# A change to a kernel

A Trainium2 kernel in raw Bass. Each change is traced through the code before it is run; then its result is given, and at the end why.

## The inputs

The reference program's inputs, by name, type and shape:

~~~text
L0_attn_x: float32 [1, 8192, 512]
L0_attn_W_in: float32 [2048, 512]
L0_attn_W_conv: float32 [1024, 1, 4]
L0_attn_W_xproj: float32 [64, 1024]
L0_attn_W_dt: float32 [1024, 32]
L0_attn_b_dt: float32 [1024]
L0_attn_A_log: float32 [1024, 16]
L0_attn_D: float32 [1024]
L0_attn_W_out: float32 [512, 1024]
L0_ffn_w_gate: float32 [1408, 512]
L0_ffn_w_up: float32 [1408, 512]
L0_ffn_w_down: float32 [512, 1408]
L0_c: float32 [1, 512]
L0_wmod: float32 [512, 3072]
~~~

## The kernel

This version passes the check below. Parts that the changes do not touch are left out, as marked.

~~~python
from contextlib import ExitStack
import concourse.bass as bass
from concourse import mybir
P = 128
F32 = mybir.dt.float32
F32R = mybir.dt.float32r
I32 = mybir.dt.int32
ALU = mybir.AluOpType
ACT = mybir.ActivationFunctionType
AX = mybir.AxisListType
LN_EPS = 1e-5
TILES = 4
T = TILES * P
SLOTS = 8
BC_RING = 4
WIN_RING = 4
# ... lines 17 to 22 stand in the diff
PART_AT = (54, 56, 58, 60)
PART_OUT_AT = (56, 58, 60, 62)
PART_BANK = (0, 1, 0, 1)
PART_ADD_AT = 3
FIRST_Z = {0: (1,), 2: (2,), 3: (3, 4)}
# ... lines 28 to 49 left out
    57: [("z", 1, 1), ("z", 2, 1)], 63: [("z", 3, 1)],
}
ACT_STEPS = {
    0: [("z_out", 3, 0)], 1: [("z_out", 4, 0), ("ln_sum", 0, 1)], 2: [("y_out", 7, -1)],
    3: [("softplus", 1, 0), ("ln_sum", 1, 1), ("ln_sum", 2, 1), ("y_out", 6, -1)],
# ... lines 55 to 70 stand in the diff
    (36, 1): [("gate", 2, 0)], (49, 1): [("gate", 3, 0)], (51, 1): [("gate", 4, 0)], (53, 0): [("gate", 5, 0)],
    (56, 0): [("x_low", 0, 1)],
}
POOL_STEPS = {
    6: [("du", 1, 0)], 13: [("newton", 0, 1)], 21: [("du", 2, 0)], 46: [("du", 3, 0)], 60: [("du", 0, 1)],
}
WIN_ORDER = [("i", j) for j in range(8)] + [("z", j) for j in range(8)]
SP_STEPS = {
    0: [("load_xr", 3, -1), ("load_win", 14, 0)], 1: [("load_xr", 2, -1)], 6: [("load_win", 15, 0)],
    11: [("load_xr", 1, -1)], 14: [("load_win", 0, 1), ("save_x1", 0, -1)], 18: [("load_xr", 0, 0)],
    23: [("load_win", 1, 1)], 27: [("load_win", 2, 1)], 30: [("load_win", 3, 1)], 32: [("save_x1", 2, -1)],
    34: [("load_win", 4, 1), ("save_x1", 1, -1)], 42: [("load_win", 5, 1)], 43: [("load_win", 6, 1)],
    46: [("load_win", 7, 1)], 47: [("load_win", 8, 1)], 50: [("save_x1", 3, -1)],
    52: [("load_win", 9, 1), ("load_win", 10, 1), ("load_win", 11, 1)], 56: [("load_x", 0, 2)], 60: [("save_bc", 0, 1)],
# ... lines 85 to 91 stand in the diff
    def __init__(self, reg, off):
        self.reg, self.off, self.parity = reg, off, off % 2
    def shift(self, d):
        return Chunk(self.reg, self.off + d)
    def at(self, per, add=0):
        assert self.reg is None or per * self.off + add > 0
        return self.place(per, add)
# ... lines 99 to 101 left out
def wait(eng, sem, value):
    if not isinstance(value, int) or value > 0:
        eng.wait_ge(sem, value)
def work_items():
    return [(kind, arg[0] if kind == "o" else arg, shift, BANK[kind, arg[0] if kind == "o" else arg])
            for pos in sorted(PE_STEPS) for kind, arg, shift in PE_STEPS[pos] if not (kind == "o" and arg[1])]
def adaln_block(nc, x, w_in, w_conv, w_x, w_dt, b_dt, a_log, d_skip, w_out, w_gate, w_up, w_down, c_vec, w_mod, out):
    L, DM = x.shape
    NB = w_out.shape[1]
    DI = NB * P
    N = a_log.shape[2]
# ... lines 113 to 116 left out
    PAIRS = NB // 2
# ... lines 118 to 123 left out
        bank = BANK[kind, arg]
# ... lines 125 to 169 left out
    with keep:
        def exists_tile(t):
            return t.reg is not None or 0 <= t.off < L // P
        def sem(name, stack=keep):
            return stack.enter_context(nc.semaphore(name))
        ident = keep.enter_context(nc.sbuf_tensor("ident", [P, P], F32))
        eps = keep.enter_context(nc.sbuf_tensor("eps", [P, 1], F32))
        one = keep.enter_context(nc.sbuf_tensor("one", [P, 1], F32))
# ... lines 178 to 180 left out
        def sb_late(name, shape):
            return late.enter_context(nc.sbuf_tensor(name, shape, F32, side="right"))
# ... lines 183 to 198 left out
        with mamba:
            def sb(name, shape, dt=F32, stack=mamba):
                return stack.enter_context(nc.sbuf_tensor(name, shape, dt))
            diag = sb("diag", [P, NB, TAPS, P])
            wx = sb("wx", [P, NB, 2 * N + R])
            wdt = sb("wdt", [DT_ROWS, DI], F32R)
            dskip = sb("dskip", [P, NB])
            rate = sb("rate", [P, NB, N])
            shift_col = sb("shift_col", [P, KT])
            scale_col = sb("scale_col", [P, KT])
            xc = [sb("xc0", [P, NB, T]), xc1]
# ... lines 210 to 212 left out
            zs = sb("zs", [P, NB, T])
            raw = sb("raw", [P, 2, TAPS - 1 + T])
            halo = sb("halo", [P, NB, TAPS - 1])
            xd = sb("xd", [P, 2, T])
            delta = sb("delta", [P, 2, 2, T])
            du = sb("du", [P, 2, 2, T])
            slot = sb("slot", [P, SLOTS, 2, T])
# ... lines 220 to 225 stand in the diff
            ln_neg = sb("ln_neg", [P, TILES])
            ln_sq = sb("ln_sq", [P, TILES])
            ln_junk = sb("ln_junk", [P, DM])
            ln_r0 = sb("ln_r0", [P, TILES])
# ... lines 230 to 235 left out
            prep_scale = [sb(f"prep_scale{i}", [P, 2 * 2 * T // QB]) for i in range(3)]
            prep_inv = [sb(f"prep_inv{i}", [P, 2 * 2 * T // QB]) for i in range(2)]
            gb_mag = sb("gb_mag", [P, KT])
            def prep_width(g):
                return sum(n * w.shape[1] for w, _, _, n, _ in PREP[g])
# ... lines 241 to 271 left out
            with setup:
# ... lines 273 to 283 left out
                c_loaded, rest_loaded = s("c_loaded"), s("rest_loaded")
# ... lines 285 to 296 left out
                with nc.Block() as block:
# ... lines 298 to 306 left out
                    def _(pool):
# ... lines 308 to 314 left out
                        pool.tensor_tensor(ln_a[:, :], ln_v[:, :], ln_a[:, :], ALU.mult).then_inc(first_newton, 1)
# ... lines 316 to 318 left out
                        pool.tensor_tensor(rstd[:, :], ln_r0[:, :], ln_a[:, :], ALU.mult).then_inc(first_newton, 1)
                        pool.wait_ge(first_newton, 4)
                        pool.tensor_tensor(neg_mr[:, :], ln_neg[:, :], rstd[:, :], ALU.mult).then_inc(first_newton, 1)
                    @block.scalar
                    def _(act):
                        act.wait_ge(c_loaded, 16)
# ... lines 325 to 328 left out
                        for s in range(TILES):
                            act.activation(xt[:, s, :], xt[:, s, :], ACT.Copy, accum_out=ln_total[:, s:s + 1]).then_inc(first_ln, 1)
                        act.wait_ge(first_ln, TILES)
                        act.activation(ln_neg[:, :], ln_total[:, :], ACT.Copy, scale=-1.0 / DM).then_inc(first_ln, 1)
# ... lines 333 to 337 left out
                        act.activation(ln_v[:, :], ln_sq[:, :], ACT.Identity, bias=coef[:, 0:1], scale=-0.5 / DM).then_inc(first_ln, 1)
                        act.activation(ln_a[:, :], ln_sq[:, :], ACT.Ln, bias=eps[:, 0:1], scale=1.0 / DM).then_inc(first_ln, 1)
                        act.wait_ge(first_ln, 2 * TILES + 3)
                        act.activation(ln_r0[:, :], ln_a[:, :], ACT.Exp, scale=-0.5).then_inc(first_ln, 1)
# ... lines 342 to 344 left out
                        act.activation(rate[:, :, :], rate[:, :, :], ACT.Exp).then_inc(a_exp, 1)
                        act.wait_ge(row_done, 1)
                        act.activation(mod_row[:, 0, :], row_ps[0:1, 0, :], ACT.Copy).then_inc(row_copied, 1)
                        act.wait_ge(first_newton, 5)
                        for s in range(TILES):
                            if s == 2:
                                act.wait_ge(row_done, 2)
                                act.activation(mod_row[:, 1, :], row_ps[0:1, 1, :], ACT.Copy).then_inc(row_copied, 1)
# ... lines 353 to 369 left out
                    def _(dve):
# ... lines 371 to 375 left out
                        dve.tensor_scalar(less[:, :], ident[0:DT_ROWS, DT_ROWS - 1:DT_ROWS], -1.0, None, ALU.mult).then_inc(split, 1)
# ... lines 377 to 395 left out
            decays_ps = ps("decays", [P, 2, 2, T])
            decay = [decays_ps[:, k, :, :] for k in range(2)]
            y_ps = [ps(f"y_ps{i}", [P, TILES, P]) for i in range(2)]
            work_ps = [ps(f"work_ps{i}", [P, T]) for i in range(2)]
            bank_ready = [sem(f"bank_ready{i}") for i in range(2)]
            bank_free = [sem(f"bank_free{i}") for i in range(2)]
            b_loaded = [sem(f"b_loaded{i}") for i in range(BC_RING)]
            c_loaded = [sem(f"c_loaded{i}") for i in range(BC_RING)]
            c_row_used = [sem(f"c_row_used{i}") for i in range(BC_RING)]
# ... lines 405 to 407 left out
            wout_loaded, rows_done, rows_out, col_done, col_out, own, mix_row, wout_done, mod_saved = (
                sem("wout_loaded"), sem("rows_done"), sem("rows_out"), sem("col_done"), sem("col_out"),
                sem("own"), sem("mix_row"), sem("wout_done"), sem("mod_saved"))
            prep_scales, prep_scaled, prep_rounding, prep_rounded = (
# ... lines 412 to 418 stand in the diff
            def exists(c):
                return c.reg is not None or 0 <= c.off < CH
            def after_scans(step, c):
                return step in ("o", "residual", "save_x1") and c.reg is None and c.off == CH - 1
            def ahead_of_loop(step, c):
                return step in ("ln_sum", "ln_square", "seed", "newton", "ln_apply") and c.reg is None and c.off == 0
            def steps(table, c, pos):
                return [(step, arg, c.shift(d)) for step, arg, d in table.get(pos, ())
                        if exists(c.shift(d)) and not after_scans(step, c.shift(d)) and not ahead_of_loop(step, c.shift(d))]
# ... lines 428 to 430 left out
            def piece_read(kind, arg, c):
                b = BANK[kind, arg]
                return bank_free[b], uses(kind, arg, c) + 1
            def last_pieces(kind):
                order = [(k, a) for k, a, _, _ in ITEMS if k == kind]
# ... lines 436 to 443 stand in the diff
                return row.unsqueeze(1).to_broadcast((P, 2, T))
            def back(c, v):
                return (v, c) if v >= 0 else (v + UNITS, c.shift(-1))
            def forth(c, v):
                return (v, c) if v < UNITS else (v - UNITS, c.shift(1))
# ... lines 449 to 451 left out
            def ring_loaded(sems, c, u):
                per = UNITS // len(sems)
                return sems[u % len(sems)], c.at(16 * per, 16 * (u // len(sems) + 1))
# ... lines 455 to 458 left out
            with nc.Block() as block:
                @block.sync
                def _(sp):
# ... lines 462 to 474 left out
                    def save_x1(s, c):
                        dst = stored[bass.ds(c.place(T, s * P), P), :]
                        wait(sp, *piece_read("o", s, c))
# ... lines 478 to 492 left out
                    def load_b(u, c):
# ... lines 494 to 497 left out
                        wait(sp, S["ub_ready"], c.at(UNITS, u - BC_RING + 1))
                        sp.dma_start(b_row[:, u % BC_RING, :], src).then_inc(b_loaded[u % BC_RING], 16)
                    def load_c(u, c):
                        src = row(N + u % N, c)
                        v, cc = back(c, u - BC_RING)
                        if exists(cc):
                            wait(sp, *c_done(v, cc))
                        elif u == 0:
                            sp.wait_ge(rows_done, 3)
                        sp.dma_start(c_row[:, u % BC_RING, :], src).then_inc(c_loaded[u % BC_RING], 16)
# ... lines 508 to 548 left out
                def _(pool):
                    def du_of(p, c):
                        wait(pool, S["xc_ready"], c.at(1, 1))
                        for j in (2 * p, 2 * p + 1):
                            wait(pool, *piece_read("d", j, c))
# ... lines 554 to 559 stand in the diff
                            wait(pool, S["ln_chain"], c.at(4, i - 4))
                        wait(pool, S["seed_ready"], c.at(4))
                        chain(pool.tensor_tensor(ln_a[:, :], ln_v[:, :], ln_a[:, :], ALU.mult), 1)
                        chain(pool.tensor_tensor(ln_a[:, :], ln_a[:, :], const[:, :], ALU.add), 2)
                        chain(pool.tensor_tensor(rstd[:, :], ln_r0[:, :], ln_a[:, :], ALU.mult), 3)
                        pool.tensor_tensor(neg_mr[:, :], ln_neg[:, :], rstd[:, :], ALU.mult).then_inc(S["ln_chain"], 1)
                    def prep_mul(g):
                        v = prep_rows(g)[:, 0:prep_width(g)]
                        pool.wait_ge(prep_scales, 5 * g + 4)
                        pool.tensor_tensor(blocks(v), blocks(v), spread(prep_inv[g % 2], prep_width(g) // QB),
                                           ALU.mult).then_inc(prep_scaled, 1)
                    def prep_close(r):
# ... lines 572 to 574 left out
                        pool.tensor_tensor(blocks(v), blocks(v), spread(prep_scale[r % 3], prep_width(r) // QB),
                                           ALU.mult).then_inc(prep_quant, 1)
                        if r in POOL_SAVES:
                            prep_save(pool, r)
                    def prepare():
                        for g in range(LAST):
                            prep_mul(g)
                            if g in WOUT_AT:
# ... lines 583 to 585 left out
                                pool.tensor_tensor(wout[:, j:j + 2, :], wout[:, j:j + 2, :],
                                                   mix_mag.unsqueeze(1).to_broadcast((P, 2, DM)), ALU.mult).then_inc(wout_done, 1)
# ... lines 588 to 591 left out
                    def times_b(u, c):
                        p, n = divmod(u, N)
                        if c.reg is None and c.off == 0 and u in range(0, SLOTS, 2):
                            g = PREP_RING + u // 2
                            pool.wait_ge(prep_saved[g], 16 * len(PREP[g]))
                        wait(pool, S["sum_done"], c.at(UNITS, u - SLOTS + 1))
                        wait(pool, *ring_loaded(b_loaded, c, u))
                        if n == 0:
                            wait(pool, S["u_ready"], c.at(PAIRS, p + 1))
                        pool.tensor_tensor(slot[:, u % SLOTS, :, :], du[:, p % 2, :, :],
# ... lines 602 to 608 stand in the diff
                        for pos in range(UNITS):
                            if exists(c):
                                times_b(pos, c)
                            v, cc = back(c, pos - POOL_LAG)
                            if exists(cc) and v not in DVE_C:
                                times_c(v, cc)
                            for step, arg, cc in steps(POOL_STEPS, c, pos):
# ... lines 616 to 618 left out
                            if c.reg is None and c.off == -1 and pos == PREP_AT:
                                prepare()
                            if c.reg is None and c.off == 0 and pos == 3:
                                prep_close(LAST)
                            if c.reg is None and c.off == CH and pos == PART_ADD_AT:
# ... lines 624 to 627 left out
                    pool.memset(state[:, :, :], 0.0).then_inc(S["cleared"], 1)
# ... lines 629 to 632 left out
                def _(act):
                    def ln_sum(s, c):
                        wait(act, S["x_loaded"], c.at(16))
                        act.activation(xt[:, s, :], xt[:, s, :], ACT.Copy, accum_out=ln_total[:, s:s + 1]).then_inc(S["ln_ready"], 1)
                    def ln_square(s, c):
                        if s == 0:
                            wait(act, S["ln_ready"], c.at(2 * TILES + 1, -TILES - 1))
                            act.activation(ln_neg[:, :], ln_total[:, :], ACT.Copy, scale=-1.0 / DM).then_inc(S["ln_ready"], 1)
# ... lines 641 to 643 left out
                    def seed(_, c):
                        wait(act, S["ln_ready"], c.at(2 * TILES + 1))
                        act.activation(ln_v[:, :], ln_sq[:, :], ACT.Identity, bias=coef[:, 0:1], scale=-0.5 / DM).then_inc(S["seed_ready"], 1)
                        act.activation(ln_a[:, :], ln_sq[:, :], ACT.Ln, bias=eps[:, 0:1], scale=1.0 / DM).then_inc(S["seed_ready"], 1)
                        wait(act, S["seed_ready"], c.at(4, -2))
                        act.activation(ln_r0[:, :], ln_a[:, :], ACT.Exp, scale=-0.5).then_inc(S["seed_ready"], 1)
                        wait(act, S["seed_ready"], c.at(4, -1))
                        act.activation(ln_a[:, :], ln_r0[:, :], ACT.Square).then_inc(S["seed_ready"], 1)
                    def ln_apply(s, c):
                        if s == 0:
                            wait(act, S["ln_chain"], c.at(4))
                        act.activation(xt[:, s, :], xt[:, s, :], ACT.Identity, bias=neg_mr[:, s:s + 1],
                                       scale=rstd[:, s:s + 1]).then_inc(S["xn_ready"], 1)
                    def h_out(k, c):
                        b = BANK["h", k]
                        wait(act, *piece_done("h", k, c))
                        act.activation(h_t[:, k, :], work_ps[b][:, :], ACT.Identity,
                                       bias=shift_col[:, k:k + 1], scale=scale_col[:, k:k + 1]).then_inc(bank_free[b], 1)
                    def in_out(j, c):
# ... lines 663 to 668 left out
                        act.activation(r[:, 0:TAPS - 1], halo[:, j, :], ACT.Copy).then_inc(S["halo_ready"], 1)
# ... lines 670 to 672 left out
                        act.activation(r[:, TAPS - 1:], work_ps[b][:, :], ACT.Copy).then_inc(bank_free[b], 1)
                    def conv_out(j, c):
                        b = BANK["c", j]
                        if j == 0 and c.reg is None and c.off == 1:
                            act.wait_ge(mod_saved, 16)
                            act.wait_ge(wout_done, PAIRS)
# ... lines 679 to 681 left out
                        act.activation(xc[c.parity][:, j, :], work_ps[b][:, :],
                                       ACT.Silu if c.reg is None and c.off == 0 else ACT.Copy).then_inc(bank_free[b], 1)
                    def z_out(j, c):
                        b = BANK["z", j]
                        if c.reg is not None or c.off > 0:
                            wait(act, *piece_read("y", j, c.shift(-1)))
# ... lines 688 to 691 left out
                        act.activation(zs[:, j, :], work_ps[b][:, :], ACT.Copy).then_inc(bank_free[b], 1)
                    def silu_x(_, c):
                        for ka in last_pieces("c").values():
                            wait(act, *piece_read(*ka, c))
# ... lines 696 to 700 left out
                    def silu_z(_, c):
                        for ka in last_pieces("z").values():
                            wait(act, *piece_read(*ka, c))
                        act.activation(zs[:, :, :], zs[:, :, :], ACT.Silu).then_inc(S["zs_ready"], 1)
                        act.preload_act_table_set("natural_log_exp_and_others")
                    def x_out(_, c):
                        b = BANK["x", 0]
                        wait(act, *piece_done("x", 0, c))
                        for i in (1, 2):
                            act.activation(dt_parts[i * R:(i + 1) * R, :], work_ps[b][2 * N:2 * N + R, :], ACT.Copy)
                        if c.reg is not None or c.off > 0:
                            wait(act, S["bc_saved"], c.at(16))
                        act.activation(bc_out[:, :], work_ps[b][0:2 * N, :], ACT.Copy).then_inc(S["bc_ready"], 1)
                    def softplus(p, c):
                        for j in (2 * p, 2 * p + 1):
                            wait(act, *piece_done("d", j, c))
                        wait(act, S["u_ready"], c.at(PAIRS, p - 1))
                        wait(act, S["decay_ready"], c.at(2 * UNITS, 2 * N * (p - 1)))
                        for i in range(2):
# ... lines 720 to 725 stand in the diff
                            wait(act, *piece_read("y", j - 2, c))
                        elif c.reg is not None or c.off > 0:
                            wait(act, *piece_read("y", NB - 2 + j, c.shift(-1)))
                        act.activation(y_t[:, j % 2, :, :], y_ps[j % 2][:, :, :], ACT.Copy).then_inc(yt_ready[j % 2], 1)
                    def part_out(s):
                        act.wait_ge(S["part_done"], s + 1)
                        act.activation(win[:, s, :, :].rearrange("p k q -> p (k q)"), work_ps[PART_BANK[s]][:, :],
                                       ACT.Copy).then_inc(S["part_out"], 1)
                    def residual(s, c):
                        b = BANK["o", s]
                        wait(act, *piece_done("o", s, c))
                        act.activation(xr[:, s, :], work_ps[b][:, :], ACT.Copy).then_inc(bank_free[b], 1)
                    def skip_out(j, c):
                        wait(act, S["xc_ready"], c.at(1, 1))
                        wait(act, S["sum_done"], c.at(UNITS, N * (j // 2 - 1) + 1))
                        act.activation(xd[:, j % 2, :], xc[c.parity][:, j, :], ACT.Copy, scale=dskip[:, j:j + 1]).then_inc(S["xd_ready"], 1)
                    def row_out(i):
# ... lines 743 to 745 left out
                        if name == "gate":
                            act.activation(gate_row, src, ACT.Copy).then_inc(rows_out, 1)
                        elif name == "shift":
                            act.activation(ffn_rows[:, 0, :], src, ACT.Copy).then_inc(rows_out, 1)
                        elif name == "scale":
                            act.activation(ffn_rows[:, 1, :], src, ACT.Identity, bias=one[:, 0:1]).then_inc(rows_out, 1)
                        else:
# ... lines 753 to 768 stand in the diff
                        if u == 0 and i == 0 and c.reg is None and c.off == 0:
# ... lines 770 to 788 stand in the diff
                                if (step, cc.reg, cc.off) == ("z_out", None, 0) and arg in LATE_Z and (step, arg, cc) not in late:
                                    continue
                                HAVE[step](arg, cc)
                                if cc.reg is None and cc.off == 0:
                                    if (step, arg) == last_h_out:
                                        row_out(0)
                                    elif (step, arg) == ("conv_out", 1):
                                        row_out(1)
                                    elif (step, arg) == ("softplus", 0):
                                        row_out(2)
                                    elif (step, arg) == ("z_out", 2):
                                        row_out(3)
                            if c.reg is None and c.off == CH - 1 and pos in PART_OUT_AT:
                                part_out(PART_OUT_AT.index(pos))
                    last_h_out = [(step, arg) for pos in sorted(ACT_STEPS) for step, arg, d in ACT_STEPS[pos] if step == "h_out"][-1]
# ... lines 804 to 807 left out
                def _(dve):
# ... lines 809 to 813 left out
                    def gate(j, c):
# ... lines 815 to 817 left out
                        dve.tensor_tensor(xc[c.parity][:, j, :], work_ps[b][:, :], zs[:, j, :], ALU.mult).then_inc(bank_free[b], 1)
                    def prep_of(g):
# ... lines 820 to 823 left out
                        scale, inv = prep_scale[g % 3][:, 0:nb], prep_inv[g % 2][:, 0:nb]
# ... lines 825 to 833 left out
                        if down:
                            tile = PREP[g][0][2]
                            dve.tensor_scalar(scale, plain, gb_col[:, tile:tile + 1], None, ALU.mult).then_inc(prep_scales, 1)
# ... lines 837 to 849 left out
                    def signed_mix():
# ... lines 851 to 857 left out
                        dve.scalar_tensor_tensor(mix_mag, mix_mag, 0.5, sign, ALU.max, ALU.mult).then_inc(mix_row, 1)
                    def signed_gate():
# ... lines 860 to 864 left out
                        dve.tensor_scalar(gb_mag[:, :], gate, 4.0, None, ALU.mult).then_inc(own, 1)
                        chain(dve.tensor_scalar(sign, gate, 0.0, 0.5, ALU.is_ge, ALU.subtract), 2)
                        chain(dve.scalar_tensor_tensor(gb_mag[:, :], sign, 1.0, gb_mag[:, :], ALU.mult, ALU.mult), 3)
                        dve.scalar_tensor_tensor(gb_col[:, :], gb_mag[:, :], 0.5, sign, ALU.max, ALU.mult).then_inc(col_out, 1)
# ... lines 869 to 877 left out
                                prep_round(g - 1)
                        prep_of(LAST)
                    def prep_between(step, arg):
                        if step == "x_low":
# ... lines 882 to 918 stand in the diff
                                    prep_between(step, arg)
                            if c.reg is None and c.off == -1 and pos == PREP_AT:
                                prepare()
                    dve.tensor_copy(dt_parts[3 * R:, :], one[3 * R:DT_ROWS, :].to_broadcast((2, T))).then_inc(S["cleared"], 1)
# ... lines 923 to 925 left out
                def _(pe):
# ... lines 927 to 936 left out
                    def in_mm(kind):
                        def run(j, c):
                            for b, ka in last_pieces("h").items():
                                if b != BANK[kind, j]:
                                    wait(pe, *piece_read(*ka, c))
# ... lines 942 to 949 left out
                    def conv_mm(j, c):
                        if BANK["c", j] != BANK["i", j]:
                            wait(pe, *piece_read("i", j, c))
# ... lines 953 to 962 left out
                    def dt_mm(j, c):
                        if BANK["x", 0] != BANK["d", j]:
                            wait(pe, *piece_read("x", 0, c))
                        b, dst = take("d", j, c)
                        pe.matmul(dst[:, :], wdt[:, j * P:(j + 1) * P], dt_parts[:, :], start=True, stop=True).then_inc(bank_ready[b], 1)
                    def y_turn(j, c):
                        wait(pe, yt_ready[j % 2], c.at(PAIRS, j // 2 + 1))
# ... lines 970 to 973 left out
                    def part_mm(s, c):
                        b = PART_BANK[s]
                        wait(pe, *piece_read("y", PART_J - 1, c))
# ... lines 977 to 984 left out
                    def proj_mm(arg, c):
                        s, part = arg
                        b = BANK["o", s]
                        if part == 0:
                            if BANK["o", s] != BANK["y", NB - 1]:
                                wait(pe, *piece_read("y", NB - 1, c))
# ... lines 991 to 998 left out
                    def sum_states(u, c):
# ... lines 1000 to 1003 left out
                        if n == 0:
                            wait(pe, S["xd_ready"], c.at(NB, 2 * p + 2))
                            for i in range(2):
                                wait(pe, yt_ready[i], c.at(PAIRS, p))
# ... lines 1008 to 1010 left out
                        wait(pe, *c_done(u, c))
# ... lines 1012 to 1061 left out
        with ffn:
            def sb(name, shape, dt=F32, side=None):
                return ffn.enter_context(nc.sbuf_tensor(name, shape, dt, side=side))
# ... lines 1065 to 1143 left out
            def take_high(act, i):
                piece = pieces[i]
                act.wait_ge(w_turned, i + 1)
                act.activation(target(piece, 0), turn_w[i % 3][:, 0:piece[5], :], ACT.Copy).then_inc(w_hi, 1)
# ... lines 1148 to 1178 left out
            def weights_scalar(act, between):
                for i in range(UPPER):
# ... lines 1181 to 1183 left out
                    for s in range(TILES):
                        if late_before(i) >= LATE_STEPS * (s + 1) > (late_before(i - 1) if i else 0):
                            act.wait_ge(late_done, s + 1)
                            act.activation(xr[:, s, :], late_ps[s][:, :], ACT.Copy).then_inc(late_out, 1)
# ... lines 1188 to 1221 left out
            with nc.Block() as block:
# ... lines 1223 to 1245 left out
                def _(act):
# ... lines 1247 to 1257 left out
                    def seed_row(t, then_silu=True):
                        act.activation(n_half[:, :], n_sq[:, :], ACT.Identity, bias=coef[:, 0:1], scale=-0.5 / DM).then_inc(S["ln_step"], 1)
                        step(act.activation(n_log[:, :], n_sq[:, :], ACT.Ln, bias=eps[:, 0:1], scale=1.0 / DM), t, 5)
                        act.activation(n_r0[:, :], n_log[:, :], ACT.Exp, scale=-0.5).then_inc(S["ln_step"], 1)
# ... lines 1262 to 1269 left out
                    def norm(t):
                        act.activation(hn[:, t.parity, :], xa[:, t.parity, :], ACT.Identity,
                                       bias=n_mr[:, 0:1], scale=n_rstd[:, 0:1]).then_inc(S["xn_ready"], 1)
                    def x_high(t):
                        wait(act, S["x_turned"], t.at(1, 1))
                        act.activation(hx[0][:, :, :], turn_ps[0][:, :, :], ACT.Copy).then_inc(S["x_hi"], 1)
                    def end_hi(i):
# ... lines 1277 to 1281 left out
                        act.activation(end_high[i][0], turn_ps[i][:, 0:TURNS[i][1], :], ACT.Copy).then_inc(S["h_hi"], 1)
# ... lines 1283 to 1287 left out
                    def body(t):
# ... lines 1289 to 1315 left out
                        if exists_tile(before):
                            for i, (k, n) in enumerate(TURNS):
# ... lines 1318 to 1321 left out
                                act.activation(hh[0][:, k:k + n, :], turn_ps[i][:, 0:n, :], ACT.Copy).then_inc(S["h_hi"], 1)
# ... lines 1323 to 1334 left out
                def _(pool):
                    pool.wait_ge(rows_loaded, 32)
                    def body(t):
                        ahead, before = t.shift(2), t.shift(-1)
                        if exists_tile(before) and not closes(before):
# ... lines 1340 to 1343 left out
                            pool.tensor_tensor(blocks(hq[:, :]), blocks(hid[:, before.parity, :]), spread(qinv, HB),
                                               ALU.mult).then_inc(S["hx_ready"], 1)
                        if exists_tile(ahead):
                            h = hn[:, ahead.parity, :]
                            wait(pool, S["xn_ready"], ahead.at(1, 1))
                            pool.tensor_tensor(h, h, scale_row[:, :], ALU.mult).then_inc(S["aff_ready"], 1)
# ... lines 1350 to 1353 left out
                def _(dve):
# ... lines 1355 to 1357 left out
                    def hidden_scales(t):
# ... lines 1359 to 1364 left out
                        dve.tensor_scalar(amax[:, :], qscale[:, :], NUDGE, None, ALU.mult).then_inc(S["hq_chain"], 1)
                        wait(dve, S["hq_chain"], t.at(3, 2))
                        dve.reciprocal(qinv[:, :], amax[:, :]).then_inc(S["hq_chain"], 1)
                    def hidden_round(t):
# ... lines 1369 to 1377 left out
                        dve.tensor_tensor(blocks(hq[:, :]), blocks(hq[:, :]), spread(qscale, HB), ALU.mult).then_inc(S["hs_ready"], 1)
# ... lines 1379 to 1402 left out
                    def product(t, i):
# ... lines 1404 to 1406 left out
                        dve.tensor_tensor(hid[:, t.parity, a:a + n], act_gate[:, 0:n], up_ps[GB(t, i)][:, 0:n],
                                          ALU.mult).then_inc(S["prod_done"], 1)
                    def quantise_x(t):
# ... lines 1410 to 1422 left out
                        dve.tensor_tensor(blocks(xq[:, :]), blocks(xq[:, :]), spread(x_qscale, XB), ALU.mult).then_inc(S["xs_ready"], 1)
# ... lines 1424 to 1610 left out
~~~

## The check

Each version is built for the chip and then run in the instruction-level simulator with its race detector on. The run must end, and the outputs must be finite and agree with the reference within bounds. A version can fail by a data race, a semaphore race, a deadlock, NaN or inf, wrong values, a read of memory that it has not written, or a refusal by the build. The simulator fills memory that was never written with NaN and refuses most reads of bytes that still belong to an earlier tile.

## Change 1, to the kernel above

~~~diff
--- before.py
+++ after.py
@@ -17,6 +17,7 @@
 UNITS = 64
 PE_LAG = 3
 POOL_LAG = 2
+CUT = 1e30
 PARTS = 4
 PREP_AT = 20
 PART_J = 6
@@ -55,16 +56,16 @@
     4: [("ln_sum", 3, 1), ("z_out", 5, 0), ("ln_square", 0, 1)], 7: [("ln_square", 1, 1), ("ln_square", 2, 1)],
     9: [("z_out", 6, 0), ("xd", 3, 0)], 11: [("residual", 0, -1), ("ln_square", 3, 1)], 12: [("seed", 0, 1)],
     13: [("z_out", 7, 0)], 14: [("ln_apply", 0, 1)], 15: [("residual", 1, -1), ("ln_apply", 1, 1)],
-    16: [("softplus", 2, 0), ("xd", 2, 0)], 17: [("ln_apply", 2, 1)], 19: [("y_out", 1, 0), ("y_out", 0, 0)],
+    10: [("cut", 1, 0)], 16: [("softplus", 2, 0), ("xd", 2, 0)], 17: [("ln_apply", 2, 1)], 19: [("y_out", 1, 0), ("y_out", 0, 0)],
     20: [("residual", 2, -1), ("ln_apply", 3, 1)], 21: [("silu_z", 0, 0)], 22: [("h_out", 2, 1)],
-    25: [("h_out", 1, 1), ("residual", 3, -1)], 26: [("h_out", 0, 1), ("h_out", 3, 1)], 27: [("in_out", 0, 1)],
+    25: [("h_out", 1, 1), ("residual", 3, -1), ("cut", 2, 0)], 26: [("h_out", 0, 1), ("h_out", 3, 1)], 27: [("in_out", 0, 1)],
     28: [("in_out", 1, 1)], 29: [("xd", 4, 0)], 30: [("conv_out", 0, 1)], 31: [("conv_out", 1, 1)],
     34: [("in_out", 2, 1), ("xd", 5, 0), ("y_out", 3, 0), ("y_out", 2, 0)], 35: [("in_out", 3, 1)],
     36: [("conv_out", 2, 1)], 38: [("in_out", 4, 1)], 39: [("softplus", 3, 0)], 40: [("conv_out", 3, 1)],
     43: [("in_out", 5, 1)], 44: [("xd", 6, 0), ("conv_out", 4, 1)], 46: [("conv_out", 5, 1)],
-    48: [("in_out", 6, 1), ("xd", 7, 0)], 49: [("in_out", 7, 1)], 50: [("conv_out", 6, 1)], 51: [("y_out", 4, 0)],
+    47: [("cut", 3, 0)], 48: [("in_out", 6, 1), ("xd", 7, 0)], 49: [("in_out", 7, 1)], 50: [("conv_out", 6, 1)], 51: [("y_out", 4, 0)],
     52: [("y_out", 5, 0), ("conv_out", 7, 1)], 53: [("silu_x", 0, 1)], 54: [("z_out", 0, 1)], 56: [("x_out", 0, 1)],
-    58: [("softplus", 0, 1)], 61: [("z_out", 1, 1)], 62: [("xd", 1, 1), ("z_out", 2, 1)], 63: [("xd", 0, 1)],
+    58: [("softplus", 0, 1)], 61: [("z_out", 1, 1)], 62: [("cut", 0, 1), ("xd", 1, 1), ("z_out", 2, 1)], 63: [("xd", 0, 1)],
 }
 DVE_STEPS = {
     (4, 0): [("gate", 6, -1)], (5, 1): [("gate", 7, -1)], (21, 0): [("gate", 0, 0)], (32, 0): [("gate", 1, 0)],
@@ -85,7 +86,7 @@
     61: [("load_win", 12, 1)], 63: [("load_win", 13, 1)],
 }
 DVE_C = (
-    2, 3, 4, 6, 8, 9, 11, 12, 14, 15, 16, 19, 20, 21, 22, 24, 26, 27, 29, 30, 31, 34, 35, 36, 38, 39, 41, 42, 43, 44,
+    1, 2, 3, 4, 6, 8, 9, 11, 12, 13, 14, 15, 16, 18, 19, 20, 21, 22, 24, 26, 27, 29, 30, 31, 34, 35, 36, 38, 39, 41, 42, 43, 44,
     45, 47, 48, 51, 52, 53, 55, 57, 58, 59, 60, 61, 63,
 )
 class Chunk:
@@ -220,6 +221,8 @@
             b_row = sb("b_row", [P, BC_RING, T])
             c_row = sb("c_row", [P, BC_RING, T])
             bc_out = sb("bc_out", [2 * N, T])
+            first_decay = sb("first_decay", [P, 2, N])
+            carry = sb("carry", [P, 2, N])
             dt_parts = sb("dt_parts", [DT_ROWS, T], F32R)
             state = sb("state", [P, NB, N])
             ln_total = sb("ln_total", [P, TILES])
@@ -412,7 +415,7 @@
                 sem("prep_scales"), sem("prep_scaled"), sem("prep_rounding"), sem("prep_rounded"))
             names = ("x_loaded bc_ready bc_saved cleared ln_ready seed_ready ln_chain xn_ready halo_ready "
                      "xc_ready zs_ready dt_ready "
-                     "u_ready ub_ready decay_ready scan_done half_used state_saved "
+                     "u_ready ub_ready decay_ready scan_done state_saved first_ready carried cut_done seam_ready "
                      "sum_done xd_ready rows_seen part_done part_out").split()
             S = {n: sem(n) for n in names}
             last_h = [(k, a) for k, a, _, _ in ITEMS if k == "h"][-1]
@@ -436,8 +439,6 @@
                 first = {(k, a): s for k, a, s, _ in ITEMS}
                 order.sort(key=lambda ka: -first[ka])
                 return {BANK[ka]: ka for ka in order}
-            def half_used(u, c):
-                return c.at(len(DVE_C), sum(v <= u for v in DVE_C))
             def c_done(u, c):
                 return c_row_used[u % BC_RING], c.at(UNITS // BC_RING, u // BC_RING + 1)
             def two(row):
@@ -554,6 +555,11 @@
                         wait(pool, S["ub_ready"], c.at(UNITS, N * (p - 1)))
                         pool.tensor_tensor(du[:, p % 2, :, :], delta[:, p % 2, :, :], xc[c.parity][:, 2 * p:2 * p + 2, :],
                                            ALU.mult).then_inc(S["u_ready"], 1)
+                        wait(pool, S["first_ready"], c.at(PAIRS, p + 1))
+                        wait(pool, S["state_saved"], c.at(UNITS, N * (p + 1) - UNITS))
+                        wait(pool, S["seam_ready"], c.at(UNITS, N * (p - 1)))
+                        pool.tensor_tensor(carry[:, p % 2, :], first_decay[:, p % 2, :], state[:, 2 * p + 1, :],
+                                           ALU.mult).then_inc(S["carried"], 1)
                     def newton(_, c):
                         def chain(op, i):
                             op.then_inc(S["ln_chain"], 1)
@@ -602,7 +608,7 @@
                                            two(b_row[:, u % BC_RING, :]), ALU.mult).then_inc(S["ub_ready"], 1)
                     def times_c(u, c):
                         h = slot[:, u % SLOTS, :, :]
-                        wait(pool, S["state_saved"], c.at(2 * UNITS, 2 * u + 2))
+                        wait(pool, S["state_saved"], c.at(UNITS, u + 1))
                         wait(pool, *ring_loaded(c_loaded, c, u))
                         pool.tensor_tensor(h, h, two(c_row[:, u % BC_RING, :]), ALU.mult).then_inc(c_row_used[u % BC_RING], 1)
                     def body(c):
@@ -720,6 +726,14 @@
                             b = BANK["d", 2 * p + i]
                             act.activation(delta[:, p % 2, i, :], work_ps[b][:, :], ACT.Softplus).then_inc(bank_free[b], 1)
                         act.preload_act_table_set("natural_log_exp_and_others")
+                        wait(act, *piece_read("d", 2 * p + 1, c))
+                        wait(act, S["carried"], c.at(PAIRS, p - 1))
+                        act.activation(first_decay[:, p % 2, :], rate[:, 2 * p + 1, :], ACT.Exp,
+                                       scale=delta[:, p % 2, 1, 0:1]).then_inc(S["first_ready"], 1)
+                    def cut(p, c):
+                        wait(act, S["first_ready"], c.at(PAIRS, p + 1))
+                        wait(act, S["u_ready"], c.at(PAIRS, p + 1))
+                        act.activation(delta[:, p % 2, 1, 0:1], one[:, :], ACT.Copy, scale=CUT).then_inc(S["cut_done"], 1)
                     def y_out(j, c):
                         wait(act, S["sum_done"], c.at(UNITS, N * (j // 2 + 1)))
                         if j >= 2:
@@ -753,16 +767,13 @@
                             act.activation(mix_mag, src, ACT.Abs, scale=2.0)
                             act.activation(mix_raw, src, ACT.Copy).then_inc(rows_out, 1)
                     HAVE = {"ln_sum": ln_sum, "ln_square": ln_square, "seed": seed, "ln_apply": ln_apply, "h_out": h_out, "in_out": in_out, "conv_out": conv_out,
-                            "z_out": z_out, "silu_x": silu_x, "silu_z": silu_z, "x_out": x_out, "softplus": softplus,
+                            "z_out": z_out, "silu_x": silu_x, "silu_z": silu_z, "x_out": x_out, "softplus": softplus, "cut": cut,
                             "y_out": y_out, "xd": skip_out, "residual": residual}
-                    def save_state(u, i, c):
+                    def save_state(u, c):
                         p, n = divmod(u, N)
-                        if u in DVE_C:
-                            wait(act, *((S["half_used"], half_used(u, c)) if i == 0 else c_done(u, c)))
-                            act.activation(state[:, 2 * p + i, n:n + 1], decay[u % 2][:, i, T - 1:T], ACT.Copy).then_inc(S["state_saved"], 1)
-                        elif i == 0:
-                            wait(act, S["scan_done"], c.at(2 * UNITS, 2 * u + 2))
-                            act.activation(state[:, 2 * p:2 * p + 2, n], slot[:, u % SLOTS, :, T - 1], ACT.Copy).then_inc(S["state_saved"], 2)
+                        h = decay[u % 2] if u in DVE_C else slot[:, u % SLOTS, :, :]
+                        wait(act, S["scan_done"], c.at(UNITS, u + 1))
+                        act.activation(state[:, 2 * p:2 * p + 2, n], h[:, :, T - 1], ACT.Copy).then_inc(S["state_saved"], 1)
                     def decays(u, i, c):
                         p, n = divmod(u, N)
                         v, cc = back(c, u - 2)
@@ -770,19 +781,30 @@
                             act.wait_ge(prep_rounded, len(PREP))
                         if n == 0:
                             wait(act, *piece_read("d", 2 * p + i, c))
-                        if exists(cc) and v in DVE_C:
-                            wait(act, S["state_saved"], c.at(2 * UNITS, 2 * (u - 2) + i + 1))
+                            if i == 1:
+                                wait(act, S["cut_done"], c.at(PAIRS, p + 1))
+                        if exists(cc) and v in DVE_C and i == 0:
+                            wait(act, S["state_saved"], c.at(UNITS, u - 1))
+                            wait(act, *c_done(v, cc))
                         act.activation(decay[u % 2][:, i, :], delta[:, p % 2, i, :], ACT.Exp,
                                        scale=rate[:, 2 * p + i, n:n + 1]).then_inc(S["decay_ready"], 1)
+                    def seam(u, c):
+                        p, n = divmod(u, N)
+                        h = slot[:, u % SLOTS, 1, 0:1]
+                        if n == 0:
+                            wait(act, S["carried"], c.at(PAIRS, p + 1))
+                        wait(act, S["ub_ready"], c.at(UNITS, u + 1))
+                        act.activation(h, h, ACT.Identity, bias=carry[:, p % 2, n:n + 1]).then_inc(S["seam_ready"], 1)
                     def body(c):
                         for pos in range(UNITS):
                             v, cc = back(c, pos - 2)
                             saving = exists(cc) and (exists(c) or pos < 2)
-                            for i in range(2):
-                                if saving:
-                                    save_state(v, i, cc)
-                                if exists(c):
+                            if saving:
+                                save_state(v, cc)
+                            if exists(c):
+                                for i in range(2):
                                     decays(pos, i, c)
+                                seam(pos, c)
                             first = c.reg is None and c.off == 0
                             late = [("z_out", j, c) for j in FIRST_Z.get(pos, ())] if first else []
                             for step, arg, cc in late + steps(ACT_STEPS, c, pos):
@@ -882,37 +904,31 @@
                             prep_round(LAST - 1)
                             prep_round(LAST)
                     HAVE = {"x_low": x_low, "gate": gate}
-                    def scan(u, i, c):
+                    def scan(u, c):
                         p, n = divmod(u, N)
-                        if n == 0 and i == 0:
-                            wait(dve, S["state_saved"], c.at(2 * UNITS, 2 * (N * (p + 1) - UNITS)))
-                        wait(dve, S["decay_ready"], c.at(2 * UNITS, 2 * u + i + 1))
-                        if i == 0:
-                            wait(dve, S["ub_ready"], c.at(UNITS, u + 1))
-                        d, h = decay[u % 2][:, i, :], slot[:, u % SLOTS, i, :]
-                        dve.tensor_tensor_scan(d if u in DVE_C else h, d, h, state[:, 2 * p + i, n:n + 1],
+                        if n == 0:
+                            wait(dve, S["state_saved"], c.at(UNITS, N * (p + 1) - UNITS))
+                        wait(dve, S["decay_ready"], c.at(2 * UNITS, 2 * u + 2))
+                        wait(dve, S["seam_ready"], c.at(UNITS, u + 1))
+                        d = decay[u % 2].rearrange("p a t -> p (a t)")
+                        h = slot[:, u % SLOTS, :, :].rearrange("p a t -> p (a t)")
+                        dve.tensor_tensor_scan(d if u in DVE_C else h, d, h, state[:, 2 * p, n:n + 1],
                                                ALU.mult, ALU.add).then_inc(S["scan_done"], 1)
-                    def times_c(u, i, c):
-                        if i == 0:
-                            wait(dve, *ring_loaded(c_loaded, c, u))
-                        wait(dve, S["scan_done"], c.at(2 * UNITS, 2 * u + i + 1))
-                        op = dve.tensor_tensor(slot[:, u % SLOTS, i, :], decay[u % 2][:, i, :], c_row[:, u % BC_RING, :], ALU.mult)
-                        if i == 0:
-                            op.then_inc(S["half_used"], 1)
-                        else:
-                            op.then_inc(c_row_used[u % BC_RING], 1)
+                    def times_c(u, c):
+                        wait(dve, *ring_loaded(c_loaded, c, u))
+                        wait(dve, S["scan_done"], c.at(UNITS, u + 1))
+                        dve.tensor_tensor(slot[:, u % SLOTS, :, :], decay[u % 2], two(c_row[:, u % BC_RING, :]),
+                                          ALU.mult).then_inc(c_row_used[u % BC_RING], 1)
                     def body(c):
                         for pos in range(UNITS):
                             if exists(c):
-                                scan(pos, 0, c)
-                                scan(pos, 1, c)
+                                scan(pos, c)
                             for step, arg, cc in steps(DVE_STEPS, c, (pos, 0)):
                                 HAVE[step](arg, cc)
                                 if cc.reg is None and cc.off == 0:
                                     prep_between(step, arg)
                             if exists(c) and pos in DVE_C:
-                                times_c(pos, 0, c)
-                                times_c(pos, 1, c)
+                                times_c(pos, c)
                             for step, arg, cc in steps(DVE_STEPS, c, (pos, 1)):
                                 HAVE[step](arg, cc)
                                 if cc.reg is None and cc.off == 0:
~~~

### Trace

1. Hunks in order.
- Adds `CUT = 1e30`.
- `ACT_STEPS` gains `cut` at positions 10, 25, 47 (pairs 1, 2, 3) and 62 (pair 0 of the next chunk).
- `DVE_C` gains units 1, 13, 18.
- New SBUF tensors `first_decay`, `carry`, each `[P, 2, N]`.
- Semaphores: `half_used` goes; `first_ready`, `carried`, `cut_done`, `seam_ready` come.
- Helper `half_used` removed.
- `du_of` gains a Pool multiply into `carry` from `first_decay` and `state[:, 2p+1, :]`.
- Pool `times_c` waits on `state_saved` at one count per unit.
- `softplus` writes `first_decay`; new `cut` overwrites `delta[:, p%2, 1, 0:1]`.
- `save_state` becomes one copy from PSUM `decay` or `slot`.
- `decays` gains waits; new `seam` adds `carry` into `slot[:, u%8, 1, 0]`; ACT loop reordered.
- DVE `scan` and `times_c` become one instruction per unit over 2T elements.

2. Sizes. UNITS = 64; `WIN_ORDER` has 8 blocks of each kind and `y_out` runs 0..7, so NB = 8, PAIRS = 4, N = 16, T = 512. `decay[k]` is 1024 fp32 per partition, two banks. SBUF grows by 2 × 128 bytes per partition.

3. Arithmetic. Does the merged scan give the old result? At element T the decay is exp(rate × 1e30). The printed `rate` line takes `Exp`, and the negation is in left-out lines; since `decays` computes exp(rate × delta) as a decay, rate is taken as negative, giving a finite argument and result 0. The state at T is then 0 × h + ub + carry, with carry = exp(rate × delta0) × state[2p+1], the old first step. `cut` waits `u_ready` p+1 and `first_ready` p+1, so `du` and `first_decay` have read the true delta. The values agree.

4. Counts. `scan_done` and `state_saved` now step once per unit; every printed wait uses `c.at(UNITS, ...)`. `decay_ready` stays at two per unit; `scan` waits 2u+2. For u = 0, 17, 63 that is 2, 36, 128. `first_ready`, `carried`, `cut_done` each step four times per chunk, in pair order 0 (previous body), 1, 2, 3, matching `c.at(PAIRS, p + 1)`. A wait on the old scale in left-out lines cannot be seen.

5. SBUF orderings of new names.
- `first_decay[p%2]`: written after `piece_read("d", 2p+1)` covers the softplus write; overwrite waits `carried` p−1, the multiply of pair p−2. Read by Pool after `first_ready` p+1.
- `carry[p%2]`: overwrite waits `seam_ready` N(p−1), all seams of pair p−2; `seam` waits `carried` at n = 0.
- `state[:, 2p+1, :]` read by Pool: `state_saved` at 16(p+1)−64 covers the previous chunk. In chunk 0 the wait drops out and the writer is `pool.memset(state...)`, with lines 629 to 632 left out. The next write, `save_state(16p)`, follows `scan_done`, `seam_ready`, `carried`: closed.
- `delta[...,1,0]` after `cut`: `decays` at n = 0, i = 1 waits `cut_done`. The later softplus overwrite waits `decay_ready`, which follows it.
- `slot` element: `ub_ready` u+1, then `seam`, then `scan` on `seam_ready` u+1.

6. Deadlock by position. Pair 1: softplus ACT 3, `du` Pool 6, `cut` ACT 10, use at 16. Pair 2: softplus 16, `du` 21, `cut` 25; `seam_ready` 16 is reached at ACT 15. Pair 3: 39, 46, 47, use at 48; `seam_ready` 32. Pair 0: 58, 60, 62; `state_saved` 16 of the running chunk and `seam_ready` 48 are past. Does Pool reaching 46 need ACT past 47? Pool at 46 runs `times_b(46)` (`sum_done` 39) and `times_c(44)` is skipped since 44 is in `DVE_C`; at 45, unit 43 is skipped likewise. At 60, unit 58 is in `DVE_C`. At 21, unit 19; at 6, unit 4: the same. For a Pool unit v, `times_c(v)` at Pool v+2 follows `times_b(v+2)`, and `save_state(v)` at ACT v+2 precedes `seam(v+2)`: no cycle. The DVE steps `gate` depend on PE pieces whose table is left out; `seam(pos)` binds ACT to Pool at the same position, as `scan` already bound DVE.

7. Pool units, for example u = 5. `scan` writes `slot`; `save_state(5)` reads `slot` after `scan_done` 6; `decays(7)` overwrites `decay[1]` after that wait on the same queue; Pool waits `state_saved` 6. All ordered.

8. The removed waits. Old `save_state` for a `DVE_C` unit waited `half_used` or `c_done`, so ACT read the PSUM bank only after DVE's `times_c` had finished reading it. The new code has only `wait(act, S["scan_done"], c.at(UNITS, u + 1))` before `act.activation(state[...], h[:, :, T - 1], ...)` with `h = decay[u % 2]`. DVE's `times_c` waits on `c_loaded` and on the same `scan_done` value, then reads all of `decay[u % 2]`. The `c_done(v, cc)` wait now stands in `decays`, which comes after `save_state` in the ACT loop.

9. Is anything else between those two reads? Chunk 0, u = 1: ACT at position 2 runs `save_state(0)`, `decays(2)`, `seam(2)`; these wait on `scan_done` 1, `ub_ready` 3. At position 3, `save_state(1)` waits `scan_done` 2. DVE runs `scan(1)`, then `times_c(1)`, both readers released by `scan_done` = 2. `ub_ready` 3 rests on `b_loaded` and `sum_done` at u−7, not on `c_done(1)`. Middle, u = 34: `decays(35)` waits `c_done(33)` only if 33 is in `DVE_C`, and it is not; `times_b(35)` waits `sum_done` 28. Last, u = 63: saved at position 1 of the next body, after `scan_done` waits on unit 62 at most. In the other direction `times_c` never waits on `state_saved`. The two reads, ScalarE and VectorE, of the same two banks on all 128 partitions are unordered, and ACT is likely blocked on `scan_done`, so they start together.

10. The Trainium skill, page "PSUM — Partial Sum Buffer", states that two engines on one bank and quadrant at once raise `PSUM_COLLISION`, a ScalarE read against a VectorE read included, and that colliding readers mostly get wrong data. The pair of step 9 is that case.

11. Operand legality. `scan` takes one PSUM tensor input, one SBUF input and an SBUF scalar, and writes fp32; `times_c` has one PSUM input. Pool touches only SBUF. The same page limits one bank per instruction for matmul output; the Trainium skill, page "Advanced Engine Details and Errata", says trn2 can read several PSUM banks in one instruction. `one[:, :]` is `[P, 1]`, matching the `cut` output.

12. Weighing. Counts, values and SBUF orderings close; no deadlock shows in the printed lines. The missing order between `save_state(u)` and DVE `times_c(u)` on PSUM holds on every schedule, first at unit 1 of chunk 0. Both accesses are reads, so some doubt remains over whether the detector reports it. The forecast is a PSUM bank conflict, a data race.

Verdict before the run: it fails with a data race (chance of passing: 35 in 100).

### Result

The version failed with a data race.

~~~text
PsumBankConflict: PSUM bank conflict (core 0): Activation READ(decays) and the earlier DVE READ(decays) both use PSUM bank 2, partitions 0-31, and nothing orders them: the earlier instruction is DVE instruction #129 and engine Activation is only synchronized with DVE instructions through #128.
Prior Instruction I-21987 : DVE TensorTensor wait:S[scan_done]>=2 out=[dt.float32@slot_set+1024:[[8192, 128], [1, 1024]]] in=[dt.float32@decays_set+1024:[[2048, 128], [1, 1024]], dt.float32@c_row_set+512:[[2048, 128], [0, 2], [1, 512]]] op=AluOpType.mult  update:S[c_row_used1]++1
Current Instruction I-10116 : ACT Activation wait:S[scan_done]>=2 out=[dt.float32@state_set+1:[[128, 128], [16, 2]]] in=[dt.float32@decays_set+1535:[[2048, 128], [512, 2]], 0, 1, 0] func=ActivationFunctionType.Copy  update:S[state_saved]++1
~~~

## Trying a fix

Steps 8 and 9 found this fault: in the message, ACT `save_state(1)` and DVE `times_c(1)` both wait only for `scan_done` 2 and read `decays`, bank 2. For `DVE_C` units, `save_state` must again wait on `c_done`, which `decays` awaits anyway, so no new ring arises.

~~~diff
--- before.py
+++ after.py
@@ -773,5 +773,5 @@
                         p, n = divmod(u, N)
                         h = decay[u % 2] if u in DVE_C else slot[:, u % SLOTS, :, :]
-                        wait(act, S["scan_done"], c.at(UNITS, u + 1))
+                        wait(act, *(c_done(u, c) if u in DVE_C else (S["scan_done"], c.at(UNITS, u + 1))))
                         act.activation(state[:, 2 * p:2 * p + 2, n], h[:, :, T - 1], ACT.Copy).then_inc(S["state_saved"], 1)
                     def decays(u, i, c):
~~~

`times_c(u)` waits for `scan(u)` and raises `c_row_used` when it completes, so the state copy now follows both DVE accesses. The next count on that semaphore, for u + 4, comes after this ACT wait. Pool units keep their wait. `decays(u + 2)` already needed the same count at that ACT position, so a deadlock is unlikely. The remaining risk is a left-out wait on the old count scale, or a later fault that this one hid. Chance of passing: 80 in 100.

The patched version passed the check.

The run confirms the cure in the simulator: the state copy of a `DVE_C` unit is now ordered after DVE's multiply (not run on a chip). It keeps the merged scan and multiply; those two reads can no longer overlap. "must again wait on `c_done`" is too strong: `times_c` waiting on `state_saved` would order them too (not tried). "which `decays` awaits anyway" and "already needed the same count" fail for unit 63 of the last chunk, which no `decays` follows.

## Why change 1 failed

The deciding rule is on the Trainium skill's page "PSUM — Partial Sum Buffer": two engines may not use one bank and quadrant at once, reads against reads included. Before the change, for a `DVE_C` unit, the copy of the first half waited on `half_used` and that of the second on `c_done`, so DVE had finished with each bank. On a chip, where the reads overlap in time, the page gives an error and mostly wrong data for colliding readers (not run for this kernel).

The trace in hindsight. Steps 8 and 9 decided it, and the missing order that they name holds. The result settles the doubt of step 12: two reads are reported. The patched version's pass supports the arithmetic of step 3 and the counts of step 4 in the simulator. Steps 3, 4, 5 and 6 rested partly on left-out lines (the sign of `rate`, old-scale waits, the order after the `state` memset, the PE table). Step 9's "they start together" was a guess: the check reports a missing order, not a simultaneous start. In the patched version the `c_done(v, cc)` wait in `decays` is implied by the one in `save_state`, earlier in the same ACT queue.

To carry over. When a rewrite merges instructions or moves waits and two engines use the same PSUM bank in the same 32-partition quadrant, reads against reads included, check that one access is ordered after the other's completion, directly or through other waits. A shared wait on the producer does not by itself order the two.
